# A change to a kernel

A Trainium2 kernel in raw Bass. Each change is traced through the code before it is run; then its result is given, and at the end why.

## The inputs

The reference program's inputs, by name, type and shape:

~~~text
x: float32 [4, 1024, 256]
ctx_1024: float32 [4, 77, 256]
g_xattn: float32 [1]
g_ffn: float32 [1]
L0_xattn_Wq: float32 [256, 256]
L0_xattn_Wk: float32 [256, 256]
L0_xattn_Wv: float32 [256, 256]
L0_xattn_Wo: float32 [256, 256]
L0_xattn_bq: float32 [256]
L0_xattn_bk: float32 [256]
L0_xattn_bv: float32 [256]
L0_xattn_bo: float32 [256]
L0_ffn_Wg: float32 [256, 8]
L0_ffn_W1: float32 [8, 256, 512]
L0_ffn_W2: float32 [8, 512, 256]
~~~

## The kernel

This version passes the check below. Parts that the changes do not touch are left out, as marked.

~~~python
from contextlib import ExitStack
import numpy as np
import concourse.bass as bass
from concourse import mybir
F32 = mybir.dt.float32
F32R = mybir.dt.float32r
BF16 = mybir.dt.bfloat16
I32 = mybir.dt.int32
ALU = mybir.AluOpType
ACT = mybir.ActivationFunctionType
AX = mybir.AxisListType
P = 128
B, S, D = 4, 1024, 256
KEYS = 77
HEADS, DH = 16, 16
E, H = 8, 512
EPS = 1e-5
LOW = -3e38
N = B * S
NT = N // P
DC = D // P
HC = H // P
UNITS = 2 * NT
UH = HEADS // 2
QH = UH // 2
HALF = P // 2
LONG = 64
SHORT = KEYS - LONG
PITCH = 16
HP = 78
MAIN = QH * LONG
KW = MAIN + UH * PITCH
CHUNKS = UH // 2
KC = CHUNKS + 1
VW = DH + 1
GT = 2
NG = NT // GT
GPB = NG // B
CHOICES = 2
NJ = (CHOICES * N + E * (P - 1)) // P
TPE = N // P
SIZES = [4] * 7 + [2, 2]
GROUPS = [(sum(SIZES[:i]), n) for i, n in enumerate(SIZES)]
RMAX = max(SIZES)
NB = E * TPE
BC = NB // P
SPARE = 2 * P
AREA = N + SPARE
OPENED = 2 ** 15 + 2 ** 13
LAST_LAG = [0, 1, 2, 3, 4, 5]
STORE_LAG = [5, 5]
YB = 6
YS = 6
FLIGHT = 4
STAGES = 3
FULL_AT = 16
STARTS = [0, CHOICES * FULL_AT - E, NJ]
JW = max(STARTS[1], STARTS[2] - STARTS[1])
TABLE = [44, 75]
TABLE_LAG = [[0, 1, 2, 9, 10, 11], [0, 1, 2, 3, 4, 5]]
FFN = UNITS - 2
XBUF = 5
XG = 4
RL = 4
HW = 512
WP = 4
def constants():
    p = np.arange(P)[:, None]
    row = np.arange(P)[None, :]
    e = np.arange(E)[None, :]
    at_head = np.arange(KW)[None, :]
    long_head, short = at_head // LONG, at_head - MAIN
    parts = {
        "ident": p == row,
        "own4": p % HALF // DH == np.arange(QH)[None, :],
        "own8": p // DH == np.arange(UH)[None, :],
        "long": p // LONG == np.arange(2)[None, :],
        "short": (p // PITCH == np.arange(UH)[None, :]) & (p % PITCH < SHORT),
        "before": p < row,
        "lowest": E - e + 0 * p,
        "slot": row[:, 0:JW] + 0 * p,
        "base": AREA * e + 0 * p,
        "first": np.concatenate([AREA * i + P * np.arange(TPE)[None, :] for i in range(E)], 1) + 0 * p,
        "block": np.concatenate([P * ((p + c * P) % TPE) for c in range(BC)], 1),
        "block_w": np.concatenate([(p + c * P) // TPE * DC * H for c in range(BC)], 1),
        "heads": np.where(at_head < MAIN, p % HALF == long_head,
                          (p // HALF * QH + p % HALF == short // PITCH) & (p % HALF < QH) & (short % PITCH < SHORT)),
        "zero": np.zeros((P, SPARE // P * D)),
    }
    at, cols = {}, 0
    for name, a in parts.items():
        at[name] = (cols, cols + a.shape[1])
        cols += a.shape[1]
    return np.concatenate([a.astype(np.float32) for a in parts.values()], 1), at
def build(nc, x, ctx_in, g_xattn, g_ffn, wq, wk, wv, wo, bq, bk, bv, bo, wg, w1, w2, consts, out):
    _, at = constants()
    FIRST = at["before"][0]
    xn2_dram = nc.dram_tensor("xn2_scratch", (N, D), F32).ap()
    xe_dram = nc.dram_tensor("xe_scratch", (E * AREA, D), F32).ap()
    x1_dram = nc.dram_tensor("x1_scratch", (N, D), F32).ap()
    y_dram = nc.dram_tensor("y_scratch", (E * AREA, D), I32).ap()
    rows = lambda a: a.rearrange("(t p) d -> p t d", p=P)
    x_rows = rows(x.rearrange("b s d -> (b s) d"))
    out_rows = rows(out.rearrange("b s d -> (b s) d"))
# ... lines 105 to 107 left out
    with ctx:
        def sem(name):
            return ctx.enter_context(nc.semaphore(name))
        def place(stack, name, shape, dt=F32):
            return stack.enter_context(nc.sbuf_tensor(name, shape, dt))
        cst = place(ctx, "cst", [P, at["heads"][0]])
        C = lambda name: cst[:, at[name][0]:at[name][1]]
        ident = C("ident")
        counters = place(ctx, "counters", [P, 2, P], BF16)
        logits = place(ctx, "logits", [P, NT, E + 1])
# ... lines 118 to 124 left out
        both = place(ctx, "both", [P, RMAX, E], BF16)
# ... lines 126 to 128 left out
        total = place(ctx, "total", [P, RMAX])
        scale = place(ctx, "scale", [P, RMAX])
        count = place(ctx, "count", [P, E])
        parts = place(ctx, "parts", [P, NT, CHOICES])
# ... lines 133 to 137 left out
        EW = DC * H
# ... lines 139 to 168 left out
        with ExitStack() as middle:
# ... lines 170 to 182 left out
            heads = place(middle, "heads", [P, KW], F32R)
            topT = place(middle, "topT", [P, GT * P], F32R)
            small = place(middle, "small", [P, 48])
            bq_sb, bk_sb, recip = small[:, 0:DC], small[:, 2:2 + DC], small[:, 4:4 + GT * UH]
# ... lines 187 to 191 left out
        with ExitStack() as a:
# ... lines 193 to 200 left out
            short1 = place(a, "short1", [P, 2, UH * VW])
            top = [[place(a, f"top{i}{j}", [P, P]) for j in range(GT)] for i in range(2)]
            xs0, xs4 = (place(a, f"xs{i}", [P, GT, D]) for i in (0, 4))
            wg_sb = place(a, "wg_sb", [P, DC, E])
# ... lines 205 to 226 left out
        pair = [ctx.enter_context(nc.psum_tensor(f"pair{i}", [P, 2, HW], F32)) for i in range(4)]
# ... lines 228 to 237 left out
        d_tables = sem("d_tables")
        p_init, p_xb, p_wlo = (sem("p_" + n) for n in ("init", "xb", "wlo"))
        p_kblock, p_klo, p_wqo, v_bo, v_bvw, t_bo, a_wq, a_wo, d_heads, a_heads = (
            sem(n) for n in ("p_kblock", "p_klo", "p_wqo", "v_bo", "v_bvw", "t_bo", "a_wq", "a_wo", "d_heads",
# ... lines 242 to 247 left out
        t_long = sem("t_long")
        t_xnT, t_q, t_max, t_top, t_score, t_pv, t_attnT, t_wo, t_xn2T, t_logit = (
            sem("t_" + n) for n in ("xnT", "q", "max", "top", "score", "pv", "attnT", "wo", "xn2T", "logit"))
        a_tanh, a_kT, a_khi = (sem("a_" + n) for n in ("tanh", "kT", "khi"))
        a_xnT, a_q, a_top, a_exp, a_attnT, a_xn2T, a_whi = (
            sem("a_" + n) for n in ("xnT", "q", "top", "exp", "attnT", "xn2T", "whi"))
        v_init, v_kblock, v_klo, v_vals, v_var1, v_attn, v_attnT = (
            sem("v_" + n) for n in ("init", "kblock", "klo", "vals", "var1", "attn", "attnT"))
# ... lines 256 to 271 left out
        SLOTS = range(-7, TABLE[1] + TABLE_LAG[1][-1] + 2)
        UB = UNITS // B
        EARLY, BIAS, TABLES = SLOTS[0] + 1, 1, 0
        def group_at(s, lag):
            g, off = divmod(s - lag, 2 * GT)
            return g if not off and 0 <= g < NG else None
        def front_at(s, lag, second):
            if s == second:
                return 1
            g = group_at(s, lag)
            return None if g == 1 else g
# ... lines 283 to 294 left out
        def half_at(s, lag):
            v, odd = divmod(s - lag, GT)
            return v if not odd and 0 <= v < UNITS // GT else None
        def unit(u):
            return u if 0 <= u < UNITS else None
        max_unit = lambda s: unit(s + 3)
        top_half = lambda s: half_at(s, 0)
        score_half = lambda s: half_at(s, 1)
        pv_half = lambda s: half_at(s, 2)
        def unit_parts(u):
            v, i = divmod(u, GT)
            g, c = divmod(v, 2)
            return v, i, g, c
        def route_at(s, lag):
            for r, (t0, n) in enumerate(GROUPS):
                late = LAST_LAG[lag] if r == len(GROUPS) - 1 else lag
                if s == 2 * (t0 + n - 1) + 9 + late:
                    return r
        count_group = lambda s: route_at(s, 3)
        phase_of = lambda t: int(t >= FULL_AT)
        def plan_row_stores():
            at_slot, queue = {}, []
            for s in SLOTS:
                for r, (t0, n) in enumerate(GROUPS):
                    if s == 2 * (t0 + n - 1) + 9 + STORE_LAG[r == len(GROUPS) - 1]:
                        queue += [(r, t, k) for t in range(t0, t0 + n) for k in range(CHOICES)]
                take = 1 if s < UNITS + 3 else 2
                at_slot[s], queue = queue[:take], queue[take:]
            assert not queue
            assert all(s < FFN - 2 for s in SLOTS for _, t, _ in at_slot[s] if phase_of(t) == 0)
            return at_slot
        row_stores = plan_row_stores()
        def rows_stored(i, t):
            return 16 * CHOICES * len(range(i, t, STAGES))
        def sum_after(t):
            t0, n = next(g for g in GROUPS if g[0] <= t < sum(g))
            known = t0 + n // 2 if t0 >= FULL_AT and t < t0 + n // 2 else t0 + n
            return min(NJ, max(STARTS[1] + E, CHOICES * known + E - 1))
        def plan_gathers():
            at_half, sum_slot, last = {}, {}, 0
            for t in range(NT):
                free = sum_slot[t - YB] + 1 if t >= YB else 0
                for k in range(CHOICES):
                    last = at_half[t, k] = max(last + 1 + (k and t % 2 and t < 12), 2 * (sum_after(t) + 2), 2 * free)
                sum_slot[t] = max(last // 2 + 2, sum_slot.get(t - 1, 0) + 1)
            return at_half, {j: t for t, j in sum_slot.items()}
        gather_at, sum_at = plan_gathers()
        def table_at(s, step):
            for ph in range(2):
                if s == TABLE[ph] + TABLE_LAG[ph][step]:
                    return ph
        ffn_at = lambda s: s - FFN - 3 if s >= FFN else None
        FFN_REST = range(ffn_at(SLOTS[-1]) + 1, NJ + 2)
        def w2_piece(s, lag):
            k, odd = divmod(s - UNITS + 14 - lag, 2)
            return k if not odd and 0 <= k < E else None
        def value_step(s):
            for b in range(B):
                at_slots = [-4, -1] if b == 0 else [UB * b - 9, UB * b - 5]
                if s in at_slots:
                    return 2 * b + at_slots.index(s)
        def key_step(s):
            for b in range(1, B):
                for c in range(DC):
                    if s == UB * b - 12 + 4 * c:
                        return b, c
        def key_split(s):
            return (0, s + 5) if s + 5 in range(DC) else key_step(s - 1)
        def weight_piece(s):
            return s // 5 if s % 5 == 2 and 0 <= s // 5 < E else None
        def weight_part(s):
            k, i = divmod(s - 2, 5)
            return (k, i) if 0 <= k < E and i < WP else None
        def shared_steps(s):
            steps = (("xn2T", xn2T_group(s)), ("xnT", xnT_group(s)), ("value", value_step(s) if s > 0 else None),
                     ("top", top_half(s)),
                     ("q", q_group(s)), ("count", count_group(s)), ("block", table_at(s, 5)),
                     ("value", value_step(s) if s <= 0 else None), ("bias", 0 if s == BIAS else None),
                     ("logit", logit_group(s)), ("attnT", attnT_group(s)), ("wo", wo_group(s)))
            return [step for step in steps if step[1] is not None]
        shared_order = [step for s in SLOTS for step in shared_steps(s)]
        shared_place = {step: shared_bank[n % 2] for n, step in enumerate(shared_order)}
        drained_by = {"top": a_top, "xnT": v_xnT, "q": v_q, "attnT": v_attnT, "wo": v_x1, "xn2T": a_xn2T, "logit": v_logit, "value": v_vals, "block": v_rows, "bias": v_bo}
        route_steps = [["best0", "equal0", "lowest0", "key0", "pick0"],
                       ["masked", "best1", "equal1", "lowest1", "part"],
# ... lines 380 to 382 left out
        def route_names(r, lag):
            halves = GROUPS[r][0] >= FULL_AT
            if lag == 3:
                return [None, None, "place"] + ["mid"] * halves + ["count"] + ["open0", "opened0"] * halves
            if lag == 4:
                return ["placed", "at"] + (["open1", "opened1"] if halves else ["open0"] + ["opened0"] * (r > 0))
            return route_steps[lag]
        def route_plan(s):
            plan = []
            steps = [(route_at(s, lag), lag) for lag in range(len(route_steps)) if route_at(s, lag) is not None]
            for r, lag in sorted(steps):
                plan += [name and (name, r) for name in route_names(r, lag)]
            return plan
        route_order = [step for s in SLOTS for step in route_plan(s) if step]
        routed_at = {step: n + 2 for n, step in enumerate(route_order)}
        ROUTED = 1 + len(route_order)
        x1_stores = [len(range(i, NG, XBUF)) for i in range(XBUF)]
        def part_of(w, e):
            return w[:, e * EW:(e + 1) * EW]
        def key_block(b, c):
            k = kT[:, c, b * KEYS:(b + 1) * KEYS]
            return ((kblock[:, 0:MAIN].rearrange("p (h k) -> p h k", k=LONG),
                     k[:, 0:LONG].unsqueeze(1).broadcast_to([P, QH, LONG]), C("own4").unsqueeze(2).broadcast_to([P, QH, LONG])),
                    (kblock[:, MAIN:KW].rearrange("p (h k) -> p h k", k=PITCH)[:, :, 0:SHORT],
                     k[:, LONG:KEYS].unsqueeze(1).broadcast_to([P, UH, SHORT]), C("own8").unsqueeze(2).broadcast_to([P, UH, SHORT])))
        def long_parts(v):
            step = (UH + 2) * VW
            return ((0, CHUNKS - 1, v[:, :, 0:(CHUNKS - 1) * step].rearrange("p c (n m) -> p c n m", m=step)[:, :, :, 0:2 * VW]),
                    (CHUNKS - 1, CHUNKS, v[:, :, (CHUNKS - 1) * step:].unsqueeze(2)))
        block = ctx.enter_context(nc.Block())
        @block.sync
        def _(sp):
            def load_x(g):
                if g >= XBUF:
                    sp.wait_ge(d_x1[g % XBUF], 16 * (g // XBUF))
                    sp.wait_ge(a_xn2, g - XBUF + 1)
                sp.dma_start(xs[g % XBUF][:, :, :], x_rows[:, GT * g:GT * g + GT, :]).then_inc(d_x[g % XBUF], 16)
# ... lines 420 to 432 left out
            def load_w1(k):
                if k >= 2:
                    sp.wait_ge(p_wlo, WP * (k - 1))
                sp.dma_start(raw[k % 2][:, :].rearrange("p (c n) -> p c n", c=DC),
                             w1[k].rearrange("(c p) n -> p c n", p=P)).then_inc(d_raw[k % 2], 16)
            load_w1(0)
            load_w1(1)
            def load_w2(k):
                if k < 2:
                    sp.wait_ge(p_wlo, WP * (E - 1 + k))
                else:
                    sp.wait_ge(v_w2lo, k - 1)
                sp.dma_start(raw[k % 2][:, :].rearrange("p (c n) -> p c n", c=HC),
                             w2[k].rearrange("(c p) n -> p c n", p=P)).then_inc(d_raw[k % 2], 16)
            def addresses(src, i, n, top):
                return nc.values_load_multi_w_load_instructions(
                    src[0:1, i:i + n], engines=(mybir.EngineType.SP,), min_val=0, max_val=top,
                    skip_runtime_bounds_check_because="they are rows of an expert's area by their making")[1]
            def load_stage(t):
                i = t % STAGES
                if t >= STAGES:
                    sp.wait_ge(d_xe[i], rows_stored(i, t))
                sp.wait_ge(d_xn2, 16 * (t // GT + 1))
                sp.dma_start(stage[i][:, :], xn2_dram[t * P:(t + 1) * P, :]).then_inc(d_stage[i], 16)
# ... lines 457 to 471 left out
            def ffn(j):
                i = j + 2 + XG
                if XG - 1 <= i < NJ:
                    load_x_block(i)
                i = j - 2
                if 0 <= i < NJ:
                    sp.wait_ge(a_y, i + 1)
                    if i >= FLIGHT:
                        sp.wait_ge(d_y[i % FLIGHT], 16 * (i // FLIGHT))
                    sp.dma_start(y_dram[bass.ds(block_row[i], P), :], y_sb[i % YS][:, :].bitcast(I32)).then_inc(d_y[i % FLIGHT], 16)
# ... lines 482 to 509 left out
                        sp.dma_start(xe_dram[bass.ds(row, SPARE), :].rearrange("(p j) d -> p (j d)", p=P),
                                     consts[:, at["zero"][0]:at["zero"][1]]).then_inc(d_zero, 16)
                if s in range(FFN - 4, FFN - 4 + XG - 1):
                    load_x_block(s - FFN + 4)
                if FFN <= s <= FFN + 2:
                    ffn(ffn_at(s))
            def load_x1(t):
                if t >= YB:
                    sp.wait_ge(d_out[t % YB], 16 * (t // YB))
                sp.dma_start(x1s[t % YB][:, :], x1_rows[:, t, :]).then_inc(d_x1s[t % YB], 16)
            def store_sum(t):
                sp.wait_ge(v_sum, CHOICES * (t + 1))
                sp.dma_start(out_rows[:, t, :], x1s[t % YB][:, :]).then_inc(d_out[t % YB], 16)
            for j in range(FFN_REST[0], max(sum_at) + 2):
                ffn(j)
                if j == FFN_REST[0]:
                    sp.wait_ge(v_logit, NG)
                    for i in range(XBUF):
                        sp.wait_ge(d_x1[i], 16 * x1_stores[i])
                    for t in range(YB):
                        load_x1(t)
                if j - 1 in sum_at:
                    store_sum(sum_at[j - 1])
                if j - 3 in sum_at and sum_at[j - 3] + YB < NT:
                    load_x1(sum_at[j - 3] + YB)
            for i in range(YB):
                sp.wait_ge(d_out[i], 16 * len(range(i, NT, YB)))
        @block.gpsimd
        def _(pool):
            pool.memset(counters[:, 1, :], 1.0).then_inc(p_init, 1)
            pool.memset(exponent, -0.5).then_inc(p_init, 1)
            for c in range(DC):
                pool.dma_start(bk_sb[:, c:c + 1], bk[c * P:(c + 1) * P].unsqueeze(1)).then_inc(d_bk, 16)
            for c in range(DC):
                pool.dma_start(bv_sb[:, c:c + 1], bv[c * P:(c + 1) * P].unsqueeze(1)).then_inc(d_bv, 16)
            for pair_ in top:
                for tile in pair_:
                    pool.memset(tile[:, :], 0.0).then_inc(p_init, 1)
            pool.wait_ge(p_init, 2)
            own = [0]
            def link(ins):
                own[0] += 1
                ins.then_inc(p_own, 1)
                pool.wait_ge(p_own, own[0])
            def scales(mv, ve, rs, nr, done):
                n = ve.shape[1]
                link(pool.tensor_scalar(ve, mv[:, :, 1], EPS, None, ALU.add))
                link(pool.tensor_tensor(rs, ve, exponent[:, 0:n], ALU.pow))
                for i in range(n):
                    ins = pool.tensor_scalar(nr[:, i:i + 1], mv[:, i, 0:1], rs[:, i:i + 1], -1.0, ALU.mult, ALU.mult)
                ins.then_inc(done, 1)
            def store_rows(r, t, k, s):
                i = t % STAGES
                j = ffn_at(s) + 1 if s > FFN + 2 else None
                if j is not None and k == 0:
                    pool.wait_ge(a_hT, j + 1)
                if j is not None and k == 1:
                    pool.wait_ge(a_relu, j + 3)
                pool.wait_ge(v_route, routed_at["at", r])
                pool.wait_ge(d_stage[i], 16 * (t // STAGES + 1))
                pool.indirect_dma_start(xe_dram[:, :], bass.IndirectOffsetOnAxis(ap=list_at[:, k, t:t + 1], axis=0),
                                        stage[i][:, :], None).then_inc(d_xe[i], 16)
            def gather_y(t, k, half):
                for i in range(FLIGHT):
                    pool.wait_ge(d_y[i], 16 * len(range(i, sum_after(t), FLIGHT)))
                if t >= YB:
                    pool.wait_ge(v_sum, CHOICES * (t - YB + 1))
                j, late = divmod(half, 2)
                if j < NJ and not late:
                    pool.wait_ge(a_hT, j + 1)
                if j < NJ - 2 and late:
                    pool.wait_ge(a_relu, j + 3)
                if NJ - 2 <= j < NJ and late:
                    pool.wait_ge(a_y, j)
                pool.indirect_dma_start(ys[t % YB][:, k, :].bitcast(I32), None, y_dram[:, :],
                                        bass.IndirectOffsetOnAxis(ap=list_at[:, k, t:t + 1], axis=0)
                                        ).then_inc(d_ys[t % YB][k], 16)
# ... lines 587 to 651 left out
        def _(act):
# ... lines 653 to 657 left out
            def ffn(j):
                i = j - 2
                if 0 <= i < NJ:
                    act.wait_ge(t_y, i + 1)
                    if i >= YS:
                        act.wait_ge(d_y[(i - YS) % FLIGHT], 16 * ((i - YS) // FLIGHT + 1))
                    act.activation(y_sb[i % YS][:, :], bank[5][:, 0:D], ACT.Copy).then_inc(a_y, 1)
                if 0 <= j < NJ:
                    act.wait_ge(t_hT, j + 1)
# ... lines 667 to 670 left out
                    act.activation(hThi[j % 2][:, :, :].rearrange("p c n -> p (c n)"), bank[2 + j % 2][:, :],
                                   ACT.Copy).then_inc(a_hT, 1)
                i = j + 3
                if i < NJ:
                    act.wait_ge(t_xgT, i + 1)
                    if i >= 2:
                        act.wait_ge(t_h, i - 1)
                    if i == 0:
                        for k in range(1, 4):
                            act.wait_ge(d_x1[k], 16 * x1_stores[k])
                    act.activation(xgThi[i % 2][:, :, :].rearrange("p c n -> p (c n)"), xg_bank(i)[:, 0:D],
                                   ACT.Copy).then_inc(a_xgT, 1)
                i = j + 2
                if 0 <= i < NJ:
                    act.wait_ge(t_h, i + 1)
                    act.wait_ge(v_hsq, i)
                    act.activation(hrelu[:, :], bank[i % 2][:, :], ACT.Relu).then_inc(a_relu, 1)
            for s in SLOTS:
                if s > FFN + 2:
                    ffn(ffn_at(s))
                g = attnT_split(s)
                if g is not None:
                    act.wait_ge(t_attnT, g + 1)
                    act.wait_ge(t_wo, g)
                    act.activation(attnThi[:, :, :].rearrange("p c n -> p (c n)"), shared_place["attnT", g],
                                   ACT.Copy).then_inc(a_attnT, 1)
                g = xn2T_group(s)
                if g is not None:
                    act.wait_ge(t_xn2T, g + 1)
                    act.wait_ge(t_logit, g)
                    act.activation(xn2T[:, :, :].rearrange("p c n -> p (c n)"), shared_place["xn2T", g],
                                   ACT.Copy).then_inc(a_xn2T, 1)
                g = xnT_group(s)
                if g is not None:
                    act.wait_ge(t_xnT, g + 1)
                    act.wait_ge(t_q, g)
                    act.activation(xnThi[:, :, :].rearrange("p c n -> p (c n)"), shared_place["xnT", g],
                                   ACT.Copy).then_inc(a_xnT, 1)
                g = q_group(s)
                if g is not None:
                    act.wait_ge(t_q, g + 1)
                    if g >= 2:
                        act.wait_ge(t_score, 2 * (g - 1))
                    for c in range(DC):
                        ins = act.activation(qhi[g % 2][:, c, :], shared_place["q", g][:, c * GT * P:(c + 1) * GT * P],
                                             ACT.Identity, bias=bq_sb[:, c:c + 1])
                    ins.then_inc(a_q, 1)
                v = top_half(s)
                if v is not None:
                    act.wait_ge(t_top, v + 1)
                    act.wait_ge(t_score, v)
                    act.activation(topT[:, :], shared_place["top", v][:, 0:GT * P], ACT.Copy, scale=-1.0).then_inc(a_top, 1)
                g = norm2_apply(s)
                if g is not None:
                    act.wait_ge(p_nr2, g + 1)
                    act.wait_ge(d_xn2, 16 * g)
                    act.wait_ge(t_xn2T, g)
                    for i in range(GT):
                        ins = act.activation(xn2[:, i, :], xs[g % XBUF][:, i, :], ACT.Identity,
                                             bias=nr2[:, i:i + 1], scale=rs2[:, i:i + 1])
                    ins.then_inc(a_xn2, 1)
                g = norm1_apply(s)
                if g is not None:
                    act.wait_ge(p_nr1, g + 1)
                    act.wait_ge(d_x[g % XBUF], 16 * (g // XBUF + 1))
                    act.wait_ge(t_xnT, g)
                    for i in range(GT):
                        ins = act.activation(xn[:, i, :], xs[g % XBUF][:, i, :], ACT.Identity,
                                             bias=nr1[:, i:i + 1], scale=rs1[:, i:i + 1])
                    ins.then_inc(a_xn, 1)
                v = score_half(s)
                if v is not None:
                    act.wait_ge(t_long, v + 1)
                    if v >= 2:
                        act.wait_ge(t_pv, v - 1)
                    act.activation(probT[v % 2][:, 0:CHUNKS, :].rearrange("p n q -> p (n q)"),
                                   pair[1][:, :, :].rearrange("p j n -> p (j n)"), ACT.Exp, scale=DH ** -0.5)
                    act.wait_ge(t_score, v + 1)
                    act.activation(probT[v % 2][:, CHUNKS, :], bank[4][:, 0:GT * P], ACT.Exp,
                                   scale=DH ** -0.5).then_inc(a_exp, 1)
                if s == EARLY:
                    act.wait_ge(d_wq, 16)
                    act.activation(wqhi[:, :, :], wq_sb[:, :, :], ACT.Copy).then_inc(a_wq, 1)
                    act.wait_ge(d_bk, 16 * DC)
                    act.wait_ge(t_k, 1)
                    act.activation(kT[:, 0, :], bank[2][:, 0:B * KEYS], ACT.Identity,
                                   bias=bk_sb[:, 0:1]).then_inc(a_kT, 1)
                step = key_split(s)
                if step:
                    b, c = step
# ... lines 761 to 763 left out
                    else:
                        act.wait_ge(v_kblock, n + 1)
                    act.activation(khi[b % 2][:, c, :], kblock[:, :], ACT.Copy).then_inc(a_khi, 1)
                if s == EARLY + 1:
                    act.wait_ge(t_k, 2)
# ... lines 769 to 771 left out
                if s == -3:
                    act.wait_ge(d_heads, 16)
                    act.activation(heads[:, :], heads_sb[:, :], ACT.Copy).then_inc(a_heads, 1)
                if s == -1:
                    act.wait_ge(d_wo, 32)
                    act.activation(wohi[:, :, :], wo_sb[:, :, :], ACT.Copy).then_inc(a_wo, 1)
                    act.wait_ge(d_gate, 32)
                    act.activation(tg[:, :], gates[:, :], ACT.Tanh).then_inc(a_tanh, 1)
# ... lines 780 to 785 left out
                if k is not None:
                    act.wait_ge(d_raw[k % 2], 16 * (k // 2 + 1))
                    act.activation(part_of(w1hi, k), raw[k % 2][:, :], ACT.Copy).then_inc(a_whi, 1)
                k = w2_piece(s, 0)
                if k is not None:
# ... lines 791 to 796 left out
                    act.wait_ge(d_raw[k % 2], 16 * (E // 2 + k // 2 + 1))
                    act.activation(part_of(w2hi, k), raw[k % 2][:, :], ACT.Copy).then_inc(a_w2hi, 1)
                if FFN <= s <= FFN + 2:
                    ffn(ffn_at(s))
# ... lines 801 to 803 left out
        def _(pe):
            def three_pass(dst, hi_l, lo_l, hi_r, lo_r, n):
                passes = [(l, r) for l, r in ((hi_l, hi_r), (hi_l, lo_r), (lo_l, hi_r))]
                for k in range(n):
                    for i, (l, r) in enumerate(passes):
                        mm = pe.matmul(dst, l(k), r(k), start=(k == 0 and i == 0), stop=(k == n - 1 and i == 2))
                return mm
            pe.wait_ge(d_ctx, 16)
            pe.wait_ge(d_wk, 16)
            def key_product(c):
                for d in range(DC):
                    mm = pe.matmul(bank[2 + c][:, 0:B * KEYS], wk_sb[:, d, c * P:(c + 1) * P],
                                   ctxT[:, d, :, :], start=(d == 0), stop=(d == DC - 1))
                mm.then_inc(t_k, 1)
# ... lines 818 to 820 left out
            def take_shared():
                if shared_n[0] >= 2:
                    what, n = shared_order[shared_n[0] - 2]
                    if what == "count":
                        pe.wait_ge(v_route, routed_at["count", n])
                    else:
                        pe.wait_ge(drained_by[what], n + 1)
                shared_n[0] += 1
            weights_at = [None] * NJ
            def ffn(j):
                if 0 <= j < NJ:
# ... lines 832 to 834 left out
                    for c in range(HC):
                        mm = pe.transpose(bank[2 + j % 2][:, c * P:(c + 1) * P], hsq[j % 2][:, c * P:(c + 1) * P], ident)
                    mm.then_inc(t_hT, 1)
                i = j + 3
                if i < NJ:
# ... lines 840 to 846 left out
                    for c in range(DC):
                        mm = pe.transpose(xg_bank(i)[:, c * P:(c + 1) * P], xg[i % XG][:, c * P:(c + 1) * P], ident)
                    mm.then_inc(t_xgT, 1)
                i = j + 2
# ... lines 851 to 879 left out
            def row_tiles(dst, stationary, moving, start, stop):
                for j in range(2):
                    rows_ = slice(j * HALF, (j + 1) * HALF)
                    mm = pe.matmul(dst(j), stationary[rows_], moving[rows_], start=start, stop=stop)
                return mm
            for s in SLOTS:
# ... lines 886 to 888 left out
                if g is not None:
                    take_shared()
                    pe.wait_ge(a_xn2, g + 1)
                    for c in range(DC):
                        for i in range(GT):
                            mm = pe.transpose(shared_place["xn2T", g][:, (c * GT + i) * P:(c * GT + i + 1) * P],
                                              xn2[:, i, c * P:(c + 1) * P], ident)
                    mm.then_inc(t_xn2T, 1)
                g = xnT_group(s)
                if g is not None:
                    take_shared()
                    pe.wait_ge(a_xn, g + 1)
                    for c in range(DC):
                        for i in range(GT):
                            mm = pe.transpose(shared_place["xnT", g][:, (c * GT + i) * P:(c * GT + i + 1) * P],
                                              xn[:, i, c * P:(c + 1) * P], ident)
                    mm.then_inc(t_xnT, 1)
                def value_product(n):
                    b, part = divmod(n, 2)
                    take_shared()
                    pe.wait_ge(p_copies, DC if b == 0 else 2 * DC)
                    pe.wait_ge(d_wv, 16)
                    keys = (ctx_long, ctx_short)[part]
                    for d in range(DC):
                        mm = pe.matmul(shared_place["value", n][:, 0:D], keys[:, d, b, :, :].rearrange("p m k -> p (m k)"),
                                       wv_sb[:, d, :], start=(d == 0), stop=(d == DC - 1))
                    mm.then_inc(t_v, 1)
                if s == EARLY + 1:
                    key_product(1)
                vs = score_half(s)
                if vs is not None:
                    v = vs
                    g, c = divmod(v, 2)
                    b = g // GPB
                    pe.wait_ge(a_top, v + 1)
                    pe.wait_ge(a_exp, v)
                    pe.wait_ge(v_q, g + 1)
                    if v == 0:
                        pe.wait_ge(a_heads, 1)
                    if v % (2 * GPB) < 2:
                        if b == 0:
                            pe.wait_ge(v_klo, c + 1)
                        else:
                            pe.wait_ge(p_klo, DC * (b - 1) + c + 1)
                    passes = ((khi[b % 2][:, c, :], qhi[g % 2][:, c, :]), (khi[b % 2][:, c, :], qlo[g % 2][:, c, :]),
                              (klo[b % 2][:, c, :], qhi[g % 2][:, c, :]), (heads[:, :], topT[:, :]))
                    for n in range(2):
                        for i, (k, q) in enumerate(passes):
                            mm = row_tiles(lambda j: pair[1][:, j, n * GT * P:(n + 1) * GT * P], k[:, n * P:(n + 1) * P], q,
                                           i == 0, i == 3)
                    mm.then_inc(t_long, 1)
                nv = value_step(s)
                if nv is not None and s > 0:
                    value_product(nv)
                v = top_half(s)
                if v is not None:
                    take_shared()
                    pe.wait_ge(v_max, GT * (v + 1))
                    for i in range(GT):
                        mm = pe.transpose(shared_place["top", v][:, i * P:(i + 1) * P], top[v % 2][i][:, :], ident)
                    mm.then_inc(t_top, 1)
                g = q_group(s)
                if g is not None:
                    take_shared()
                    pe.wait_ge(v_xnT, g + 1)
                    pe.wait_ge(p_wqo, 1)
                    for c in range(DC):
                        cs = slice(c * P, (c + 1) * P)
                        mm = three_pass(shared_place["q", g][:, c * GT * P:(c + 1) * GT * P],
                                        lambda k: wqhi[:, k, cs], lambda k: wqlo[:, k, cs],
                                        lambda k: xnThi[:, k, :], lambda k: xnTlo[:, k, :], DC)
                    mm.then_inc(t_q, 1)
                def max_product(u):
                    v, i, g, c = unit_parts(u)
                    b = g // GPB
                    pe.wait_ge(a_q, g + 1)
                    if b == 0:
                        pe.wait_ge(a_khi, c + 1)
                    else:
                        pe.wait_ge(a_khi, DC * b + c + 1)
                    if u >= 1:
                        pe.wait_ge(v_max, u)
                    q = qhi[g % 2][:, c, i * P:(i + 1) * P]
                    k = khi[b % 2][:, c, :]
                    places = lambda j: pair[0][:, j, 0:QH * HP].rearrange("p (h k) -> p h k", k=HP)
                    row_tiles(lambda j: places(j)[:, :, 0:LONG], q, k[:, 0:MAIN].rearrange("p (h k) -> p h k", k=LONG),
                              True, True)
                    for j in range(2):
                        rows_ = slice(j * HALF, (j + 1) * HALF)
                        tail = k[:, MAIN + j * HALF:MAIN + (j + 1) * HALF].rearrange("p (h k) -> p h k", k=PITCH)
                        mm = pe.matmul(places(j)[:, :, LONG:HP], q[rows_], tail[rows_, :, 0:HP - LONG], start=True, stop=True)
                    mm.then_inc(t_max, 1)
                def weighted_values(v):
                    g, c = divmod(v, 2)
                    b = g // GPB
                    pe.wait_ge(a_exp, v + 1)
                    pe.wait_ge(v_attn, v)
                    if v % (2 * GPB) == 0:
# ... lines 987 to 1005 left out
                if s == BIAS:
# ... lines 1007 to 1009 left out
                    for d in range(DC):
                        mm = pe.matmul(shared_place["bias", 0][:, 0:D], bv_wide[:, d, :], wo_sb[:, d, :],
                                       start=(d == 0), stop=(d == DC - 1))
                    mm.then_inc(t_bo, 1)
                if vs is not None:
                    for i, (k, q) in enumerate(passes):
                        mm = pe.matmul(bank[4][:, 0:GT * P], k[:, MAIN:KW], q, start=(i == 0), stop=(i == 3))
                    mm.then_inc(t_score, 1)
                r = count_group(s)
                if r is not None:
# ... lines 1020 to 1022 left out
                    if r == 0:
                        pe.wait_ge(v_counters, 1)
                        pe.wait_ge(p_init, 1)
                    dst = shared_place["count", r][:, 0:(n + 2) * E].rearrange("p (t e) -> p t e", e=E)
                    pe.matmul(dst[:, 0:n, :], counters[:, 0, :], both[:, 0:n, :], start=True, stop=(n == 1))
                    for i in range(n - 1):
# ... lines 1029 to 1038 left out
                if ph is not None:
                    take_shared()
                    pe.wait_ge(v_onehot, ph + 1)
                    n = STARTS[ph + 1] - STARTS[ph]
                    dst = shared_place["block", ph]
                    for c in range(BC):
                        pe.matmul(dst[0:1, 0:n], block_b[:, c:c + 1], onehot[:, c, 0:n], start=(c == 0), stop=(c == BC - 1))
# ... lines 1046 to 1053 left out
                if g is not None:
                    take_shared()
                    pe.wait_ge(a_xn2T, g + 1)
                    for i in range(GT):
                        for c in range(DC):
                            mm = pe.matmul(shared_place["logit", g][:, i * E:(i + 1) * E], xn2T[:, c, i * P:(i + 1) * P],
                                           wg_sb[:, c, :], start=(c == 0), stop=(c == DC - 1))
                    mm.then_inc(t_logit, 1)
                g = attnT_group(s)
                if g is not None:
                    take_shared()
                    pe.wait_ge(v_attn, 2 * (g + 1))
                    for c in range(DC):
                        for i in range(GT):
                            mm = pe.transpose(shared_place["attnT", g][:, (c * GT + i) * P:(c * GT + i + 1) * P],
                                              attn[:, i, c * P:(c + 1) * P], ident)
                    mm.then_inc(t_attnT, 1)
                g = wo_group(s)
                if g is not None:
# ... lines 1073 to 1075 left out
                    for i in range(GT):
                        rows_ = slice(i * P, (i + 1) * P)
                        mm = three_pass(shared_place["wo", g][:, i * D:(i + 1) * D],
                                        lambda k: attnThi[:, k, rows_], lambda k: attnTlo[:, k, rows_],
                                        lambda k: wohi[:, k, :], lambda k: wolo[:, k, :], DC)
# ... lines 1081 to 1086 left out
        def _(dve):
            own = [0]
            def link(ins):
                own[0] += 1
                ins.then_inc(v_own, 1)
                dve.wait_ge(v_own, own[0])
# ... lines 1093 to 1096 left out
            def route_step(name, g):
# ... lines 1098 to 1101 left out
                values = masked[:, 0:n, :] if i else logits[:, ts, 0:E]
                top = logits[:, ts, E] if i else best[:, 0:n]
                if kind == "best":
                    if i == 0:
                        dve.wait_ge(v_logit, (t0 + n) // GT)
                    return dve.tensor_reduce(top, values, AX.X, ALU.max)
                if kind == "equal":
                    return dve.tensor_tensor(chosen[:, 0:n, :], values, over_e(top), ALU.is_equal)
                if kind == "lowest":
                    return dve.tensor_tensor(chosen[:, 0:n, :], chosen[:, 0:n, :],
# ... lines 1112 to 1119 left out
                if kind == "both":
                    if g:
                        dve.wait_ge(t_rank, g)
                    return dve.tensor_tensor(both[:, 0:n, :], pick[:, 0, ts, :], pick[:, 1, ts, :], ALU.add)
                counts = shared_place["count", g][:, 0:(n + 2) * E].rearrange("p (t e) -> p t e", e=E)
                if kind == "place":
                    dve.wait_ge(t_rank, g + 1)
# ... lines 1127 to 1150 left out
                if kind == "tiny":
                    return dve.scalar_tensor_tensor(out=scale[:, 0:n], in0=total[:, 0:n], scalar=1e-8,
                                                    in1=share[g % 2][:, 0:n, E], op0=ALU.mult, op1=ALU.add)
                if kind == "one":
                    return dve.tensor_scalar(scale[:, 0:n], scale[:, 0:n], 1.0, None, ALU.add)
                if kind == "inverse":
                    return dve.reciprocal(scale[:, 0:n], scale[:, 0:n])
                if kind == "weight":
                    if i == 0:
                        return dve.tensor_scalar(parts[:, ts, 0], scale[:, 0:n], tg[:, 1:2], None, ALU.mult)
                    return dve.tensor_tensor(parts[:, ts, 1], parts[:, ts, 0], share[g % 2][:, 0:n, E], ALU.mult)
            def sum_rows(t):
                x1 = x1s[t % YB][:, :]
                dve.wait_ge(d_x1s[t % YB], 16 * (t // YB + 1))
                for k in range(CHOICES):
                    dve.wait_ge(d_ys[t % YB][k], 16 * (t // YB + 1))
                    dve.wait_ge(v_sum, CHOICES * t + k)
                    dve.scalar_tensor_tensor(out=x1, in0=ys[t % YB][:, k, :], scalar=parts[:, t, k:k + 1], in1=x1,
                                             op0=ALU.mult, op1=ALU.add).then_inc(v_sum, 1)
# ... lines 1170 to 1191 left out
            def value_ones():
                dve.wait_ge(v_init, 3)
                for i in range(2):
                    for n0, n1, part in long_parts(v_long[i]):
                        for c in range(2):
                            dve.tensor_copy(part[:, c, :, :].rearrange("p n (w e) -> p n w e", e=VW)[:, :, :, DH],
                                            C("long").unsqueeze(1).broadcast_to([P, n1 - n0, 2]))
                    ins = dve.tensor_copy(v_short[i][:, :, :].rearrange("p c (h e) -> p c h e", e=VW)[:, :, :, DH],
                                          C("short").unsqueeze(1).broadcast_to([P, 2, UH]))
                ins.then_inc(v_ones, 1)
            def key_low(c):
                dve.wait_ge(a_khi, c + 1)
                dve.tensor_tensor(klo[0][:, c, :], kblock[:, :], khi[0][:, c, :].bitcast(F32), ALU.subtract).then_inc(v_klo, 1)
            def rows_low(g):
                dve.wait_ge(a_xnT, g + 1)
                dve.tensor_tensor(xnTlo[:, :, :].rearrange("p c n -> p (c n)"), shared_place["xnT", g],
                                  xnThi[:, :, :].rearrange("p c n -> p (c n)").bitcast(F32),
                                  ALU.subtract).then_inc(v_xnT, 1)
            for s in SLOTS:
                if s > FFN + 2:
                    ffn(ffn_at(s))
                if s == TABLES:
                    dve.wait_ge(d_tables, 16)
                    dve.tensor_copy(count[:, :], C("base")).then_inc(v_route, 1)
                    dve.tensor_copy(counters[:, 0, :], C("before")).then_inc(v_counters, 1)
                    dve.tensor_copy(block_b[:, :], C("block"))
                    dve.tensor_copy(block_w[:, :], C("block_w"))
                plan = route_plan(s)
                def route_one():
                    if plan and plan[0]:
                        dve.wait_ge(v_route, routed_at[plan[0]] - 1)
                        route_step(*plan[0]).then_inc(v_route, 1)
                    if plan:
                        plan.pop(0)
                def max_step(u):
                    v, i, g, c = unit_parts(u)
                    dve.wait_ge(t_max, u + 1)
                    if v >= 2:
                        dve.wait_ge(t_top, v - 1)
                    if u == 0:
                        dve.wait_ge(p_init, 6)
                    dve.tensor_reduce(top[v % 2][i][:, :].rearrange("p (j h) -> p j h", j=2)[:, :, 0:QH],
                                      pair[0][:, :, 0:QH * HP].rearrange("p j (h k) -> p j h k", k=HP)[:, :, :, 0:KEYS],
                                      AX.X, ALU.max).then_inc(v_max, 1)
                def attn_step(v):
                    g, c = divmod(v, 2)
                    dve.wait_ge(t_pv, v + 1)
                    dve.wait_ge(v_attn, v)
                    pv = bank[5][:, 0:GT * UH * VW].rearrange("p (m e) -> p m e", e=VW)
                    dve.reciprocal(recip[:, :], pv[:, :, DH]).then_inc(v_recip, 1)
                    dve.wait_ge(v_recip, v + 1)
                    if c == 0 and g:
                        dve.wait_ge(t_attnT, g)
                    dve.tensor_tensor(attn[:, :, c * P:(c + 1) * P].rearrange("p i (h e) -> p i h e", e=DH),
                                      pv[:, :, 0:DH].rearrange("p (i h) e -> p i h e", i=GT),
                                      recip[:, :].rearrange("p (i h) -> p i h", i=GT).unsqueeze(3).broadcast_to([P, GT, UH, DH]),
                                      ALU.mult).then_inc(v_attn, 1)
                g = attnT_split(s)
                if g is not None:
                    dve.wait_ge(a_attnT, g + 1)
                    dve.tensor_tensor(attnTlo[:, :, :].rearrange("p c n -> p (c n)"), shared_place["attnT", g],
                                      attnThi[:, :, :].rearrange("p c n -> p (c n)").bitcast(F32),
                                      ALU.subtract).then_inc(v_attnT, 1)
                g2 = norm2_stats(s)
                if g2 is not None:
                    x1 = xs[g2 % XBUF][:, :, :].rearrange("p i d -> p (i d)")
                    dve.wait_ge(t_wo, g2 + 1)
                    dve.wait_ge(p_xb, g2 + 1)
                    dve.scalar_tensor_tensor(out=x1, in0=shared_place["wo", g2], scalar=tg[:, 0:1], in1=x1,
                                             op0=ALU.mult, op1=ALU.add).then_inc(v_x1, 1)
                route_one()
                g_rows = xnT_group(s)
                if g_rows is not None and g_rows != 1:
                    rows_low(g_rows)
                if s == EARLY + 1:
                    key_low(0)
                if g2 is not None:
                    dve.wait_ge(v_x1, g2 + 1)
                    for i in range(GT):
# ... lines 1271 to 1279 left out
                def value_copies(n):
                    b, part = divmod(n, 2)
                    dve.wait_ge(t_v, n + 1)
                    if b >= 2 and part == 0:
                        dve.wait_ge(t_pv, UB // GT * (b - 1))
                    src = shared_place["value", n][:, 0:D]
                    if part == 0:
                        src = src.rearrange("p (c n w e) -> p c n w e", c=2, w=2, e=DH)
# ... lines 1288 to 1302 left out
                if g is not None:
                    dve.wait_ge(a_q, g + 1)
                    for c in range(DC):
                        ins = dve.scalar_tensor_tensor(out=qlo[g % 2][:, c, :], in0=shared_place["q", g][:, c * GT * P:(c + 1) * GT * P],
                                                       scalar=bq_sb[:, c:c + 1], in1=qhi[g % 2][:, c, :].bitcast(F32),
                                                       op0=ALU.add, op1=ALU.subtract)
# ... lines 1309 to 1337 left out
                if ph is not None:
                    n = STARTS[ph + 1] - STARTS[ph]
                    src = shared_place["block", ph]
                    dve.wait_ge(t_block, ph + 1)
                    if ph == 0:
# ... lines 1343 to 1350 left out
                if g is not None:
                    dve.wait_ge(t_logit, g + 1)
                    dve.tensor_copy(logits[:, GT * g:GT * g + GT, 0:E],
                                    shared_place["logit", g][:, 0:GT * E].rearrange("p (i e) -> p i e", e=E)).then_inc(v_logit, 1)
                if s in (-2, -1):
                    value_copies(s + 2)
# ... lines 1357 to 1359 left out
                if s == BIAS:
                    dve.wait_ge(d_bo, 16)
                    dve.wait_ge(t_bo, 1)
                    dve.wait_ge(a_tanh, 1)
                    link(dve.tensor_tensor(bo_sb[:, :], shared_place["bias", 0][:, 0:D], bo_sb[:, :], ALU.add))
                    dve.tensor_scalar(bo_sb[:, :], bo_sb[:, :], tg[:, 0:1], None, ALU.mult).then_inc(v_bo, 1)
                if s in (EARLY, EARLY + 1):
# ... lines 1367 to 1404 left out
                if ph is not None:
                    link(dve.tensor_tensor(own_order[:, :, :], order[:, :].rearrange("p (c q) -> p c q", q=P),
                                           ident.unsqueeze(1).broadcast_to([P, BC, P]), ALU.mult))
                    link(dve.tensor_reduce(order_at[:, :], own_order[:, :, :], AX.X, ALU.add))
                ph = table_at(s, 2)
# ... lines 1410 to 1416 left out
                if ph is not None:
                    if ph:
                        dve.wait_ge(t_block, 1)
                    if ph == 0:
                        dve.scalar_tensor_tensor(out=in_first[:, :, :], in0=spot[:, :].unsqueeze(2).broadcast_to([P, BC, P]),
                                                 scalar=float(STARTS[1]), in1=ident.unsqueeze(1).broadcast_to([P, BC, P]),
                                                 op0=ALU.is_lt, op1=ALU.mult)
                    dve.tensor_tensor(onehot[:, :, :], spot[:, :].unsqueeze(2).broadcast_to([P, BC, JW]),
                                      C("slot").unsqueeze(1).broadcast_to([P, BC, JW]), ALU.is_equal).then_inc(v_onehot, 1)
                k = w2_piece(s, 1)
                if k is not None:
# ... lines 1428 to 1434 left out
                    if k == 5:
                        dve.wait_ge(t_score, UNITS // GT - 2)
                    if k == 6:
                        dve.wait_ge(t_score, UNITS // GT)
                    dve.wait_ge(a_w2hi, k + 1)
                    dve.tensor_tensor(part_of(w2lo, k), raw[k % 2][:, :], part_of(w2hi, k).bitcast(F32),
# ... lines 1441 to 1448 left out
_INS = ["x", "ctx_1024", "g_xattn", "g_ffn", "L0_xattn_Wq", "L0_xattn_Wk", "L0_xattn_Wv", "L0_xattn_Wo",
        "L0_xattn_bq", "L0_xattn_bk", "L0_xattn_bv", "L0_xattn_bo", "L0_ffn_Wg", "L0_ffn_W1", "L0_ffn_W2"]
def kernel(**inputs):
# ... lines 1452 to 1457 left out
    for name in _INS:
# ... lines 1459 to 1462 left out
        args.append(nc.dram_tensor(f"in_{name}", a.shape, _mybir.dt.from_np(a.dtype), kind="ExternalInput").ap())
    table = constants()[0]
    arrays["in_constants"] = table
    args.append(nc.dram_tensor("in_constants", table.shape, _mybir.dt.float32, kind="ExternalInput").ap())
    args.append(nc.dram_tensor("out", (B, S, D), _mybir.dt.float32, kind="ExternalOutput").ap())
# ... lines 1468 to 1471 left out
~~~

## The check

Each version is built for the chip and then run in the instruction-level simulator with its race detector on. The run must end, and the outputs must be finite and agree with the reference within bounds. A version can fail by a data race, a semaphore race, a deadlock, NaN or inf, wrong values, a read of memory that it has not written, or a refusal by the build. The simulator fills memory that was never written with NaN and refuses most reads of bytes that still belong to an earlier tile.

## Change 1, to the kernel above

~~~diff
--- before.py
+++ after.py
@@ -63,6 +63,7 @@
 XG = 4
 RL = 4
 HW = 512
+TOP = HALF + QH
 WP = 4
 def constants():
     p = np.arange(P)[:, None]
@@ -545,6 +546,7 @@
             for pair_ in top:
                 for tile in pair_:
                     pool.memset(tile[:, :], 0.0).then_inc(p_init, 1)
+            pool.memset(topT[:, :].bitcast(F32), 0.0).then_inc(p_init, 1)
             pool.wait_ge(p_init, 2)
             own = [0]
             def link(ins):
@@ -706,6 +708,11 @@
                     act.wait_ge(t_q, g)
                     act.activation(xnThi[:, :, :].rearrange("p c n -> p (c n)"), shared_place["xnT", g],
                                    ACT.Copy).then_inc(a_xnT, 1)
+                v = top_half(s)
+                if v is not None:
+                    act.wait_ge(t_top, v + 1)
+                    act.wait_ge(t_score, v)
+                    act.activation(topT[0:TOP, :], shared_place["top", v][0:TOP, 0:GT * P], ACT.Copy, scale=-1.0).then_inc(a_top, 1)
                 g = q_group(s)
                 if g is not None:
                     act.wait_ge(t_q, g + 1)
@@ -715,11 +722,6 @@
                         ins = act.activation(qhi[g % 2][:, c, :], shared_place["q", g][:, c * GT * P:(c + 1) * GT * P],
                                              ACT.Identity, bias=bq_sb[:, c:c + 1])
                     ins.then_inc(a_q, 1)
-                v = top_half(s)
-                if v is not None:
-                    act.wait_ge(t_top, v + 1)
-                    act.wait_ge(t_score, v)
-                    act.activation(topT[:, :], shared_place["top", v][:, 0:GT * P], ACT.Copy, scale=-1.0).then_inc(a_top, 1)
                 g = norm2_apply(s)
                 if g is not None:
                     act.wait_ge(p_nr2, g + 1)
@@ -945,7 +947,7 @@
                     take_shared()
                     pe.wait_ge(v_max, GT * (v + 1))
                     for i in range(GT):
-                        mm = pe.transpose(shared_place["top", v][:, i * P:(i + 1) * P], top[v % 2][i][:, :], ident)
+                        mm = pe.transpose(shared_place["top", v][0:TOP, i * P:(i + 1) * P], top[v % 2][i][:, 0:TOP], ident)
                     mm.then_inc(t_top, 1)
                 g = q_group(s)
                 if g is not None:
@@ -1229,7 +1231,7 @@
                     if v >= 2:
                         dve.wait_ge(t_top, v - 1)
                     if u == 0:
-                        dve.wait_ge(p_init, 6)
+                        dve.wait_ge(p_init, 7)
                     dve.tensor_reduce(top[v % 2][i][:, :].rearrange("p (j h) -> p j h", j=2)[:, :, 0:QH],
                                       pair[0][:, :, 0:QH * HP].rearrange("p j (h k) -> p j h k", k=HP)[:, :, :, 0:KEYS],
                                       AX.X, ALU.max).then_inc(v_max, 1)
~~~

### Trace

1. Hunks in order.
 - A constant `TOP = HALF + QH` is added, 64 + 4 = 68.
 - Pool gains a memset of `topT` through `bitcast(F32)`, which raises `p_init` once more.
 - On ACT the `top_half` block moves in front of the `q_group` block, and its copy shrinks to partitions 0:68.
 - The PE transpose now takes `top[v % 2][i][:, 0:TOP]` and writes `[0:TOP, ...]` of the shared bank.
 - DVE at `u == 0` waits `p_init` for 7, formerly 6.

2. Count of `p_init`. The increments are `counters` 1, `exponent` 1, the four `top` tiles 4 and `topT` 1, total 7. `dve.wait_ge(p_init, 7)` is met exactly by the last. Pool's own wait for 2 follows all seven memsets on its queue. The Trainium skill states that GpSimd's queue is strict FIFO, and only Pool raises this semaphore in the printed lines. PE's wait for 1 still covers the first memset, `counters[:, 1, :]`.

3. Shapes. Input `[128, 68]` transposes to `[68, 128]`, with `ident` over the 128 contraction rows. The output starts at partition 0, and columns 0:128 and 128:256 of fp32 fit one 2 KiB bank. ACT reads `[0:68, 0:256]`, precisely what the two transposes write. Stale PSUM rows 68..127 are not read.

4. Do 68 rows hold all the maxima? DVE writes `top` as `(j h)` with `j=2`, taking `[:, :, 0:QH]`: columns 0..3 and 64..67. The last is 67, inside 0:68. In `heads`, long columns select `p % HALF == long_head`, which is 0..3; short columns require `p % HALF < QH`. No nonzero row lies above 67, so rows 68..127 only have to be finite.

5. Who writes `topT` rows 68..127 before the matmuls? `row_tiles` reads `moving[64:128]`, and the bank 4 product reads all 128 rows. Only the new memset writes them. Its chain is memset, `p_init` 7, DVE's max at u = 0, `v_max`, PE's `pe.wait_ge(v_max, GT * (v + 1))`. PE thus has it before the first transpose. ACT waits `t_top` 1, so its write of rows 0:68 also follows the memset. Later copies leave rows 68..127 zero.

6. Is the operand legal? GpSimd memsets SBUF, and the F32 view of an F32R tile has the same four-byte elements. Zero is exact under any rounding. Whether the builder insists on a rounded producer for an F32R operand cannot be settled here; the Trainium skill does not say.

7. Can the reordered ACT stream deadlock? The suspect cycle is ACT top, PE top, `v_max`, a DVE step behind `dve.wait_ge(a_q, g + 1)`, ACT q. At even slot s = 2v, top needs `v_max` = s + 2. But PE's `max_product(s + 2)` at slot s - 1 already executes `pe.wait_ge(v_max, u)` with u = s + 2.
 - v = 0, s = 0: unit 2 at slot -1 waits `v_max` 2, the same value.
 - v = 16, s = 32: unit 34 at slot 31 waits 34.
 - v = 31, s = 62: unit 64 does not exist, but `q_group` must precede unit 60 at slot 57, so no q copy competes.

 A q at slot s follows that on PE, so the needed maxima cannot depend on it.

8. PE issues top before q within a slot. Its `take_shared` for top waits on the step two earlier in `shared_order`, which cannot be that slot's q. If it is xnT, ACT's xnT copy still precedes top. ACT's other wait, `t_score` for v, belongs to score half v - 1 at slot 2v - 1, which PE finishes before slot 2v. That score waits `a_top` for v, given at slot 2v - 2. No cycle arises.

9. The moved q block keeps `t_q` and the `t_score` guard for `g >= 2`. DVE's low part still waits `a_q`. The bank reuse stays under `a_top` and `v_q`, so `a_top` arriving earlier in ACT's order only frees its bank after its own read.

10. Overwriting `topT`: ACT at v waits `t_score` v, raised by the final bank 4 matmul after both long products. Reuse of a `top` tile by DVE waits `t_top` v - 1. Both orders survive the narrowing.

11. Early memory under `topT`: the memset now touches its bytes at the start. The allocation lines around it are partly left out, so an early alias cannot be decided; no printed early buffer is shown on that address.

12. Weighing: no certain fault was found. The riskiest new access is the matmul's read of `topT` rows 68..127, closed by `dve.wait_ge(p_init, 7)`. The remaining doubts are the unseen allocation and the F32 view of an F32R operand. The forecast is that the version passes.

Verdict before the run: it passes the check (chance of passing: 80 in 100).

### Result

The version passed the check. It also gave the right result on a Trainium2 chip.

## Why change 1 passed

A near version failed with a data race:

~~~text
RaceCondition: Serialization hazard (Pool instruction with Q7 core 4 writing SBUF partitions 64-79 then Pool instruction with Q7 core 0 writing SBUF partitions 64-79): the earlier instruction is Pool instruction #14 and engine Pool is only synchronized with Pool instructions through #4 when the current instruction issues; two Q7 cores both reading, or both writing, the same 16 SBUF partitions at the same time can corrupt data and hang the Pool engine (seen on trn2 hardware). Make the Pool engine wait for the earlier instruction's completion before it issues the current one.
Earlier instruction:
[cut]
~~~

From that version to this one:

~~~diff
--- before.py
+++ after.py
@@ -547,5 +547,5 @@
                 for tile in pair_:
                     pool.memset(tile[:, :], 0.0).then_inc(p_init, 1)
-            pool.memset(topT[HALF:P, :].bitcast(F32), 0.0).then_inc(p_init, 1)
+            pool.memset(topT[:, :].bitcast(F32), 0.0).then_inc(p_init, 1)
             pool.wait_ge(p_init, 2)
             own = [0]
@@ -709,4 +709,9 @@
                     act.activation(xnThi[:, :, :].rearrange("p c n -> p (c n)"), shared_place["xnT", g],
                                    ACT.Copy).then_inc(a_xnT, 1)
+                v = top_half(s)
+                if v is not None:
+                    act.wait_ge(t_top, v + 1)
+                    act.wait_ge(t_score, v)
+                    act.activation(topT[0:TOP, :], shared_place["top", v][0:TOP, 0:GT * P], ACT.Copy, scale=-1.0).then_inc(a_top, 1)
                 g = q_group(s)
                 if g is not None:
@@ -718,9 +723,4 @@
                                              ACT.Identity, bias=bq_sb[:, c:c + 1])
                     ins.then_inc(a_q, 1)
-                v = top_half(s)
-                if v is not None:
-                    act.wait_ge(t_top, v + 1)
-                    act.wait_ge(t_score, v)
-                    act.activation(topT[0:TOP, :], shared_place["top", v][0:TOP, 0:GT * P], ACT.Copy, scale=-1.0).then_inc(a_top, 1)
                 g = norm2_apply(s)
                 if g is not None:
~~~

The most fragile line is the added `pool.memset(topT[:, :].bitcast(F32), 0.0)`. It follows four `top` memsets with no Pool wait between them, since `pool.wait_ge(p_init, 2)` comes after all of them. That is safe because every one starts at partition 0: Q7 core k always has the same 16 partitions, and each core takes its shares in order.

The near version wrote `topT[HALF:P, :]`. Cores are counted from the operand's start partition, so core 0 then wrote partitions 64-79 while core 4 might still be writing them for an earlier full-height memset. The message reports exactly this pair of cores, with Pool synchronized only through #4 and the earlier instruction #14. It does not print the operands; the likely pair is a `top` memset and the half-height one. The different addresses do not help, because the message's rule is about the same 16 partitions.

The deciding rule comes from the message. The Trainium skill's GPSIMD page supports it in part: consecutive Pool instructions are not a barrier between cores. The wait for 7 on DVE orders DVE after the memsets, not Pool's cores among themselves.

The moved ACT block has no part in this hazard. The half-height memset with the moved block is not run.

The trace in hindsight. The pass rests on steps 2, 5 and 7: seven increments (1 + 1 + 4 + 1), the chain from the memset to the matmul, and `GT * (v + 1)` = s + 2, already awaited one slot earlier.

Step 2 stopped at queue order and never asked which core writes which partitions, so the risk that the near version met was not examined. Step 12 named the read of rows 68..127 instead.

Step 7 leaned on the unprinted `q_group` and step 11 on unprinted allocations. The pass settles step 6's doubt about the F32 view for the build, and step 11's early alias for the check; the right result on the chip agrees.

To carry over. When a change adds a Pool memset next to others with no Pool wait between, check that their operands start at the same partition: a different start can give the same 16 partitions to another Q7 core.
